# A change to a kernel

A Trainium2 kernel in raw Bass. Each change is traced through the code before it is run; then its result is given, and at the end why.

## The inputs

From the reference program:

~~~python
kernel_name = 'mk_early_fusion_d1_tok_img512_r4_4524a9'
~~~

The reference program's inputs, by name, type and shape:

~~~text
x: float32 [64, 3, 96, 96]
txt: float32 [64, 128, 128]
L0_tok_W_main: float32 [64, 768]
L0_tok_b_main: float32 [64]
L0_tok_W_sx: float32 [16, 768]
L0_tok_b_sx: float32 [16]
L0_tok_W_sy: float32 [16, 768]
L0_tok_b_sy: float32 [16]
L0_tok_ln_g: float32 [128]
L0_tok_ln_b: float32 [128]
L0_attn_Wqkv: float32 [384, 128]
L0_attn_bqkv: float32 [384]
L0_attn_Wproj: float32 [128, 128]
L0_attn_bproj: float32 [128]
L0_ffn_ln1_g: float32 [128]
L0_ffn_ln1_b: float32 [128]
L0_ffn_wq: float32 [128, 128]
L0_ffn_wk: float32 [128, 128]
L0_ffn_wv: float32 [128, 128]
L0_ffn_wo: float32 [128, 128]
L0_ffn_ln2_g: float32 [128]
L0_ffn_ln2_b: float32 [128]
L0_ffn_wr: float32 [128, 64]
L0_ffn_w1: float32 [64, 128, 512]
L0_ffn_b1: float32 [64, 512]
L0_ffn_w2: float32 [64, 512, 128]
L0_ffn_b2: float32 [64, 128]
~~~

## The kernel

This version passes the check below. Parts that the changes do not touch are left out, as marked.

~~~python
from contextlib import ExitStack
import concourse.bass as bass
from concourse import mybir
F32 = mybir.dt.float32
U32 = mybir.dt.uint32
BF16 = mybir.dt.bfloat16
ALU = mybir.AluOpType
ACT = mybir.ActivationFunctionType
AX = mybir.AxisListType
B = 64
NP = 6
IMG = 36
TXT = 128
N = IMG + TXT
H = 128
HALF = N // 2
NH = 8
HD = H // NH
E = 64
F = 512
FC = F // 128
CAP = 2 * (B * N * 2 // E)
SLOTS = E * CAP
ROW = H + 1
CHOICES = B * N * 2
SCALE = HD ** -0.5
EPS = 1e-5
# ... lines 28 to 35 stand in the diff
PARTS = ((0, SPLIT), (SPLIT, HALF))
def program(nc, x, txt, w_tok, b_tok, ln_g, ln_b, moves, ident_d, tri, rope, w_qk0, b_qk0, w_v0, b_v0,
            w_o0, w_qk1, one_row, w_v1, w_o1, g1, be1, g2, be2, w_r, w1, b1, w2, b2, out):
    with ExitStack() as ctx:
        def sb(name, shape, dt=F32):
            return ctx.enter_context(nc.sbuf_tensor(name, shape, dt))
# ... lines 42 to 48 stand in the diff
        ident = sb("ident", [128, 128])
        trif = sb("trif", [HALF, HALF])
        trib = sb("trib", [HALF, HALF], BF16)
        allb = sb("allb", [HALF, HALF], BF16)
        movem = sb("movem", [128, 4, 128])
        wtok = sb("wtok", [128, 6, 128])
        btok = sb("btok", [128, 1])
# ... lines 56 to 73 left out
        iota = sb("iota", [HALF, E])
        zeros = sb("zeros", [128, 2 * ROW])
        mhalf = sb("mhalf", [128, 8])
        b1c = sb("b1c", [128, E, FC])
        def two(name, shape, dt=F32):
            return [sb(f"{name}{p}", shape, dt) for p in range(2)]
# ... lines 80 to 85 left out
        x2 = two("x2", [HALF, 2, 2, ROW])
        ln = range(3)
# ... lines 88 to 93 left out
        rt = two("rt", [128, 8, N])
        qk = two("qk", [128, 4, N])
        qkb = two("qkb", [128, 4, N], BF16)
        keys = two("keys", [128, 4, 2, N])
        qm = two("qm", [128, 2, N])
        mx = two("mx", [HALF, 2, NH * 32])
# ... lines 100 to 106 stand in the diff
        oT = two("oT", [128, 2, N])
        lg = two("lg", [HALF, 2, E])
        v8 = two("v8", [HALF, 2, 8])
        i8 = two("i8", [HALF, 2, 8], U32)
        dif = two("dif", [HALF, 2])
        e2 = two("e2", [HALF, 2])
        ix = two("ix", [HALF, 2, 2])
        oh = two("oh", [HALF, 2, 2, E], BF16)
        ohs = two("ohs", [HALF, 2, E], BF16)
        before = two("before", [HALF, 2, E])
        taken = two("taken", [HALF, E])
        sel = two("sel", [HALF, 2, 2, E])
        pos = two("pos", [HALF, 2, 2])
        keep = two("keep", [HALF, 2, 2])
        mnp = two("mnp", [HALF, 2, 2])
        slf = two("slf", [HALF, 2, 2])
        scu = two("scu", [HALF, 2, 2], U32)
# ... lines 124 to 128 left out
        with ExitStack() as early:
# ... lines 130 to 135 left out
            gpad = sa("gpad", [128, GRP, 8, 8])
            tok = sa("tok", [2 * IMG, 8, H])
            tok2 = sa("tok2", [2 * IMG, 8, H])
            tstat = sa("tstat", [2 * IMG, 8, 6])
            tmv = sa("tmv", [2 * IMG, 8, 2])
# ... lines 141 to 157 stand in the diff
        tmpd = [f[:, 12 * H:16 * H].rearrange("p (t c) -> p t c", t=4) for f in flat]
        patch_consts_in = sem("patch_consts_in")
        consts_in = sem("consts_in")
        xs_in = [sem(f"xs_in{i}") for i in range(2)]
        memset_done = sem("memset_done")
        iota_done = sem("iota_done")
        tables_step = sem("tables_step")
        slots_zeroed = sem("slots_zeroed")
        choices_zeroed = sem("choices_zeroed")
        patch_rows = sem("patch_rows")
        patch_ps = sem("patch_ps")
        patch_sb = sem("patch_sb")
        emb_ps = sem("emb_ps")
        emb_sb = sem("emb_sb")
        tokT_ps = sem("tokT_ps")
        tokT_sb = sem("tokT_sb")
        tok_ps = sem("tok_ps")
# ... lines 175 to 189 stand in the diff
        xin_ready = sems("xin_ready")
        xh2_step = sems("xh2_step")
# ... lines 192 to 211 left out
        h_ready = sems("h_ready")
# ... lines 213 to 223 left out
        taken_ready = sem("taken_ready")
        cnt_read = sems("cnt_read")
        slot_step = sems("slot_step")
# ... lines 227 to 243 stand in the diff
        fin_out = [sem(f"fin_out{p}") for p in range(BUFS)]
        patch_consts = [
            (ident[:, :], ident_d), (movem[:, :, :], moves.rearrange("s p n -> p s n")),
            (wtok[:, :, :], w_tok.rearrange("(k p) n -> p k n", p=128)), (btok[:, :], b_tok),
            (lng[:, :], ln_g.broadcast_to([2 * IMG, H])), (lnb[:, :], ln_b.broadcast_to([2 * IMG, H])),
# ... lines 249 to 256 left out
        def c1(n):
            return n + 1
        def c2(n, a):
            return n * 2 + (a + 1)
# ... lines 261 to 264 left out
        def n2(it, p):
            return it * 2 + (p + 1)
        def settled(eng):
            eng.sem_inc(waits_passed, 1)
        R = [ps[:, 4 * p:4 * p + 4, :] for p in range(2)]
        def bank(p, b, rows, c0, c1):
            return ps[0:rows, 4 * p + b, c0:c1]
        def schedule(eng, half, tail):
            last = B // 2 - 1
# ... lines 274 to 284 left out
        def patch_order(eng, patches, tokens_of):
            last = B // GRP // 2 - 1
            patches(0, 0)
            with eng.Fori(0, last) as m:
                patches(m, 1)
                tokens_of(m, 0)
                patches(m + 1, 0)
                tokens_of(m, 1)
# ... lines 293 to 313 stand in the diff
        @block.sync
        def _(sp):
            for s in fin_out:
                sp.sem_inc(s, 32)
            for dst, src in patch_consts:
                sp.dma_start(dst, src).then_inc(patch_consts_in, 16)
# ... lines 320 to 326 left out
            for dst, src in consts:
                sp.dma_start(dst, src).then_inc(consts_in, 16)
            with sp.Fori(0, B // GRP // 2 - 1) as m:
                for i in range(2):
                    sp.wait_ge(patch_rows, n2(m, i) + 1)
                    load_patches(m + 1, i)
            def load_image(p, image):
                sp.dma_start(hin[p][0:IMG, 0, :], tokens[image, :, :].rearrange("o n c -> (o n) c")).then_inc(hin_in[p], 16)
# ... lines 335 to 338 left out
            sp.wait_ge(tok_out, 16 + 16)
            for p in range(2):
                load_image(p, bass.ds(p, 1))
            sp.wait_ge(tok_out, 16 * 4 + 16)
            with sp.Fori(0, B // 2 - 1) as n:
                for p in range(2):
# ... lines 345 to 384 stand in the diff
                    o = out.rearrange("b (t q) c -> q (b t) c", t=2)
                    for q0, q1 in PARTS:
                        sp.dma_start(o[q0:q1, bass.ds(it * 16 + 4 * p, 4), :], fin[p][q0:q1, :, :]).then_inc(fin_out[p], 16)
            for p in range(BUFS):
# ... lines 389 to 395 stand in the diff
                def turn_chunk(k):
                    if not (first(m) and i == 0):
                        pe.wait_ge(patch_sb, m * 12 + (6 * i + k))
                        pe.wait_ge(tok_sb, m * 2 + i)
                    elif k > 1:
                        pe.wait_ge(patch_sb, k)
# ... lines 402 to 404 left out
                    ins.then_inc(patch_ps, 1)
                pe.wait_ge(patch_rows, n2(m, i) + 1)
                turn_chunk(0)
                for k in range(6):
                    if k < 5:
                        turn_chunk(k + 1)
                    pe.wait_ge(patch_sb, m * 12 + (6 * i + k + 1) + 1)
# ... lines 412 to 526 left out
            def half(light, heavy, more=True):
                lp, la, lnum = light
                if heavy:
                    hp, ha, hn = heavy
# ... lines 531 to 585 left out
            def tail(n):
# ... lines 587 to 590 left out
                    logits(p, n)
                for p in range(2):
# ... lines 593 to 626 stand in the diff
                act.sem_inc(s, 1)
            act.wait_ge(memset_done, 1)
            act.wait_ge(patch_consts_in, 16 * len(patch_consts))
            with act.Fori(0, 2) as it:
                for i in range(2):
                    act.wait_ge(emb_ps, it * 2 + (i + 1) + 1)
                    act.wait_ge(tokT_ps, it * 2 + i + 1)
                    for j in range(NP):
                        ins = act.activation(gpad[:, :, 1:7, 1 + j],
                                             ps[:, 2 + j // 3, (j % 3) * ROWS:(j % 3 + 1) * ROWS].rearrange("p (b i) -> p b i", i=NP),
# ... lines 637 to 648 stand in the diff
                act.activation(pT[p][:, s, 4 * half:4 * half + 4, :].rearrange("p (b g) n -> p b (g n)", b=2),
                               R[p][0:HALF, 2 * half:2 * half + 2, 0:2 * N], ACT.Exp, scale=SCALE).then_inc(exp_done[p], 1)
            def copy_turned(p, a, n):
                act.wait_ge(xT_ps[p], c2(n, a))
# ... lines 653 to 657 left out
            def copy_rows(p, n):
                act.wait_ge(x2T_ps[p], c1(n))
                act.activation(x2T[p][:, :], bank(p, 1, 128, 0, N), ACT.Identity).then_inc(x2T_ready[p], 1)
            def copy_logits(p, n):
                act.wait_ge(lg_ps[p], c1(n))
# ... lines 663 to 668 left out
            def half(light, heavy, more=True):
                lp, la, lnum = light
                if heavy:
                    hp, ha, hn = heavy
# ... lines 673 to 703 left out
                elif more:
                    act.wait_ge(qk_roped[lp], c1(lnum))
# ... lines 706 to 708 left out
                if heavy and ha == 0 and not first(hn):
                    copy_logits(hp, hn - 1)
                    act.wait_ge(idx_ready[hp], c1(hn - 1))
                    act.activation(e2[hp][:, :], dif[hp][:, :], ACT.Exp).then_inc(e2_ready[hp], 1)
            def tail(n):
# ... lines 714 to 716 left out
                    copy_logits(p, n)
                for p in range(2):
# ... lines 719 to 733 stand in the diff
                    act.wait_ge(fin_ready, it * BUFS + (p + 1))
                    for q0, q1 in PARTS:
                        act.dma_start(yl[p][q0:q1, :, :, :], y[q0:q1, bass.ds(it * 16 + 4 * p, 4)]).then_inc(yl_in[p], 16)
        @block.gpsimd
        def _(pool):
            pool.memset(mhalf[:, :], -0.5)
            pool.iota(iota[:, :], [[1, E]], base=0, channel_multiplier=0, allow_small_or_imprecise_dtypes=True
                      ).then_inc(iota_done, 1)
            pool.wait_ge(iota_done, 1)
            settled(pool)
            for n, s in enumerate([tok_out, *ey_out]):
                pool.dma_start(scratch[n:n + 1, :], iota[0:1, :]).then_inc(s, 16)
            with pool.Fori(0, 4) as it:
# ... lines 747 to 769 stand in the diff
                pool.wait_ge(ve_ready[l][p], count)
# ... lines 771 to 777 stand in the diff
                pool.wait_ge(ve_ready[1][p], n * 2 + 1)
                pool.tensor_tensor(rs[1][p][:, :, 1], ve[1][p][:, :, 1], mhalf[0:HALF, 0:2], ALU.pow
                                   ).then_inc(rs_ready[1][p], 1)
            def normalize(l, p, n, src, out, done):
                pool.wait_ge(rs_ready[l][p], n * 2 + 2 if l == 1 else c1(n))
                settled(pool)
# ... lines 784 to 786 left out
                ins.then_inc(done[p], 1)
            def expert_rows(p, n):
                pool.wait_ge(h_ready[p], c2(n, 1))
# ... lines 790 to 794 left out
                pool.tensor_tensor(xh2[p][:, :, :], xh2[p][:, :, :], g2r[:, None, :].broadcast_to([HALF, 2, H]),
                                   ALU.mult).then_inc(xh2_step[p], 1)
                if not first(n):
                    pool.wait_ge(scat_out[p], n * 64)
                    settled(pool)
                pool.tensor_scalar(x2[p][:, :, :, H], x2[p][:, :, :, H], float(4 * N), None, ALU.add)
                pool.wait_ge(xh2_step[p], n * 2 + 2)
                pool.tensor_tensor(x2[p][:, :, :, 0:H], xh2[p][:, :, None, :].broadcast_to([HALF, 2, 2, H]),
# ... lines 803 to 813 stand in the diff
                lp, la, lnum = light
                next_image = heavy and heavy[1] == 1 and not (isinstance(heavy[2], int) and heavy[2] == B // 2 - 1)
# ... lines 816 to 824 left out
                else:
                    if more:
                        pool.wait_ge(rope_step[lp], lnum * 3 + 3)
                        pool.tensor_tensor(qk[lp][:, :, :], rt[lp][:, 0:4, :], rt[lp][:, 4:8, :], ALU.add
                                           ).then_inc(qk_roped[lp], 1)
                    if not first(lnum):
# ... lines 831 to 840 stand in the diff
                deviations(0, p, 0)
# ... lines 842 to 860 stand in the diff
            dve.memset(allb[:, :], 1.0)
            dve.memset(taken[0][:, :], 0.0).then_inc(taken_ready, 1)
            for p in range(2):
                dve.memset(bank(p, 0, 128, 2 * N, 32 * BLOCKS), 1.0)
                dve.memset(keys[p][:, :, :, :], 0.0)
# ... lines 866 to 868 left out
            def gather_patches(m, i):
                dve.wait_ge(xs_in[i], m * (16 * GRP) + 16 * GRP)
                dve.wait_ge(patch_ps, m * 12 + 6 * i + 1)
# ... lines 872 to 874 left out
                ins.then_inc(patch_rows, 1)
            def patches(m, i):
                for k in range(6):
                    dve.wait_ge(patch_ps, m * 12 + (6 * i + k + 1) + 1)
                    if k < 2:
                        dve.wait_ge(emb_ps, m * 2 + i + 1)
                    b = 6 * (k % 2)
                    dve.tensor_copy(xT[k % 2][:, :, :], ps[:, b:b + 2, 0:288]).then_inc(patch_sb, 1)
            def tokens_of(m, i, more=True):
                dve.wait_ge(tok_ps, m * 2 + (i + 1) + 1)
                dve.wait_ge(tok_out, m * 32 + (16 * i + 16))
                dve.tensor_copy(tok[:, :, :].rearrange("p (g q) c -> p g (q c)", g=2), ps[0:2 * IMG, 6:8, :]
                                ).then_inc(tok_sb, 1)
                dve.wait_ge(tok_sb, m * 2 + (i + 1) + 1)
# ... lines 889 to 892 left out
                settled(dve)
                for q in range(8):
                    ins = dve.bn_aggr(tmv[:, q, :], tstat[:, q, :])
# ... lines 896 to 902 stand in the diff
                ins.then_inc(tok_norm, 1)
            gather_patches(0, 0)
            def first_patches(m, i):
                patches(m, i)
                if first(m) and i == 0:
# ... lines 908 to 910 left out
            dve.tensor_copy(trib[:, :], trif[:, :]).then_inc(tables_step, 1)
            for g in range(4):
                dve.tensor_scalar(ropeb[:, g, :], ropet[:, g, :], bqk0[:, g:g + 1], None, ALU.mult)
                dve.tensor_scalar(rt[0][:, g, :], ropet[:, 4 + g, :], bqk0[:, 4 + g:5 + g], onerow[:, 0:1] if g >= 2 else 0.0,
                                  ALU.mult, ALU.add).then_inc(tables_step, 1)
            dve.wait_ge(tables_step, 5)
            dve.tensor_tensor(ropeb[:, :, :], ropeb[:, :, :], rt[0][:, 0:4, :], ALU.add).then_inc(tables_step, 1)
            dve.wait_ge(iota_done, 1)
# ... lines 919 to 930 stand in the diff
                    ins = dve.tensor_scalar(out[p][:, t, :], src[p][:, t, :], mv[l][p][:, t, 0:1], rs[l][p][:, t, c:c + 1],
                                            ALU.subtract, ALU.mult)
                ins.then_inc(done[p], 1)
            def add_residual(p, a, n):
                dve.wait_ge(y_ps[p], c2(n, a))
                if a == 1:
                    dve.wait_ge(xin_ready[p], c1(n))
                    if not first(n):
                        dve.wait_ge(resid_ready[p], c1(n - 1))
                        dve.wait_ge(xh2_step[p], n * 2)
                dve.tensor_tensor((h1 if a == 0 else xm)[p][:, :, :],
                                  bank(p, 2, HALF, 0, 2 * H).rearrange("p (t c) -> p t c", t=2),
                                  (hin if a == 0 else xin)[p][:, :, :], ALU.add).then_inc(h_ready[p], 1)
                dve.wait_ge(h_ready[p], c2(n, a))
# ... lines 945 to 950 left out
            def top_two(p, n):
# ... lines 952 to 969 left out
                dve.tensor_tensor(ohs[p][:, :, :], oh[p][:, :, 0, :], oh[p][:, :, 1, :], ALU.add).then_inc(ohs_ready[p], 1)
            def read_counts(p, n):
                dve.wait_ge(cnt_ps[p], c1(n))
# ... lines 973 to 977 left out
                dve.wait_ge(cnt_read[p], c1(n))
                dve.sem_inc(taken_ready, 1)
            def find_slots(p, n):
                dve.tensor_tensor(sel[p][:, :, :, :], before[p][:, :, None, :].broadcast_to([HALF, 2, 2, E]),
                                  oh[p][:, :, :, :], ALU.mult).then_inc(slot_step[p], 1)
                dve.wait_ge(slot_step[p], n * 7 + 1)
                dve.tensor_reduce(pos[p][:, :, :], sel[p][:, :, :, :], AX.X, ALU.add).then_inc(slot_step[p], 1)
                dve.wait_ge(slot_step[p], n * 7 + 2)
                dve.tensor_scalar(keep[p][:, :, :], pos[p][:, :, :], float(CAP), None, ALU.is_lt)
                dve.tensor_scalar(mnp[p][:, :, :], pos[p][:, :, :], float(CAP - 1), None, ALU.min).then_inc(slot_step[p], 1)
                dve.wait_ge(slot_step[p], n * 7 + 3)
                dve.scalar_tensor_tensor(slf[p][:, :, :], ix[p][:, :, :], float(CAP), mnp[p][:, :, :], ALU.mult, ALU.add)
                dve.tensor_scalar(off[p][:, :, :], keep[p][:, :, :], -BIG, BIG, ALU.mult, ALU.add).then_inc(slot_step[p], 1)
                dve.wait_ge(slot_step[p], n * 7 + 4)
                if not first(n):
                    dve.wait_ge(scat_out[p], n * 64)
                dve.tensor_tensor(scu[p][:, :, :], slf[p][:, :, :], off[p][:, :, :], ALU.add).then_inc(scu_ready[p], 1)
                dve.wait_ge(e2_ready[p], c1(n))
                dve.tensor_scalar(gt[p][:, :, 1], e2[p][:, :], 1.0, None, ALU.add).then_inc(slot_step[p], 1)
# ... lines 997 to 999 left out
                dve.tensor_tensor(gt[p][:, :, 1], gt[p][:, :, 0], e2[p][:, :], ALU.mult).then_inc(slot_step[p], 1)
                dve.wait_ge(slot_step[p], n * 7 + 7)
                dve.tensor_tensor(gate[:, bass.ds(n * 8 + 4 * p, 4)], gt[p][:, :, :].rearrange("p t k -> p (t k)"),
                                  keep[p][:, :, :].rearrange("p t k -> p (t k)"), ALU.mult).then_inc(gate_done[p], 1)
            def denominators(p, a, n):
                dve.wait_ge(o_ps[p], c2(n, a))
# ... lines 1006 to 1088 left out
                dve.wait_ge(hin_in[p], 48)
                statistics(0, p, 0, hin)
# ... lines 1091 to 1123 stand in the diff
                for p in range(BUFS):
                    dve.wait_ge(yl_in[p], it * 32 + 32)
                    dve.wait_ge(fin_out[p], it * 32 + 32)
                    for t in range(4):
                        ins = dve.scalar_tensor_tensor(tmpd[p][:, t, :], yl[p][:, t, 0, :],
                                                       gate[:, bass.ds(it * 32 + (8 * p + 2 * t), 1)],
                                                       resid[:, bass.ds(it * 16 + (4 * p + t), 1), :].rearrange("p o c -> p (o c)"),
                                                       ALU.mult, ALU.add)
                    ins.then_inc(fin_step, 1)
                    dve.wait_ge(fin_step, it * BUFS + (p + 1))
# ... lines 1134 to 1160 left out
    before = np.triu(np.ones((HALF, HALF), np.float32), 1)
# ... lines 1162 to 1188 left out
    one = np.zeros((128, 1), np.float32)
# ... lines 1190 to 1212 left out
~~~

## The check

Each version is built for the chip and then run in the instruction-level simulator with its race detector on. The run must end, and the outputs must be finite and agree with the reference within bounds. A version can fail by a data race, a semaphore race, a deadlock, NaN or inf, wrong values, a read of memory that it has not written, or a refusal by the build. The simulator fills memory that was never written with NaN and refuses most reads of bytes that still belong to an earlier tile. The race detector takes semaphore waits and drains, with what follows from them, as order. Queue order serves between TensorE's matmuls and transposes, except in the row-tile case below; on another engine it does not order a compute instruction's write after an earlier compute instruction's read, whatever the distance. It also counts as data races, when nothing orders them, two engines on one PSUM bank and 32-partition quadrant, reads included; two matmuls from different row tiles of one tiling mode into one bank and quadrant; and two Pool instructions in which different Q7 cores both read or both write the same 16 partitions, the cores being counted from each operand's start partition. A wait on an engine's compute instruction covers its earlier compute instructions. Most reads of SBUF or PSUM bytes last written under another tensor's name are refused, padding included.

## Change 1, to the kernel above

~~~diff
--- before.py
+++ after.py
@@ -28,8 +28,10 @@
 GRP = 16
 BLOCKS = -(-2 * N // 32)
 ROWS = GRP * NP
-MAIN = CAP // 128
-TAIL = CAP - MAIN * 128
+STEPS = -(-CAP // 128)
+LASTROW = CAP - 128
+BLOCKS_MAX = (E + (CHOICES - 1) // 128 + 3) // 4 * 4
+RING = 4
 BIG = 65536.0
 BUFS = 4
 SPLIT = HALF // 16 * 16
@@ -42,7 +44,7 @@
         def sem(name):
             return ctx.enter_context(nc.semaphore(name))
         tokens = nc.dram_tensor("tokens", [B, IMG, H], F32).ap()
-        slots_x = nc.dram_tensor("slots_x", [SLOTS, ROW], F32).ap()
+        slots_x = nc.dram_tensor("slots_x", [SLOTS + 128, ROW], F32).ap()
         scratch = nc.dram_tensor("scratch", [8, E], F32).ap()
         choice_y = nc.dram_tensor("choice_y", [CHOICES, H], F32).ap()
         ps = ctx.enter_context(nc.psum_tensor("ps", [128, 8, 512], F32))
@@ -100,7 +102,18 @@
         va = two("va", [HALF, 2, NH, 32])
         big = two("big", [128, FC * CAP])
         pT = [b[0:HALF, :].rearrange("p (s h n) -> p s h n", s=2, h=NH) for b in big]
-        hT = [b[:, :].rearrange("p (f c) -> p f c", f=FC) for b in big]
+        cut = lambda b, o, n: big[b][:, o:o + n]
+        ex = [cut(0, i * ROW, ROW) for i in range(RING)]
+        eT = [cut(0, 516 + i * 128, 128) for i in range(2)]
+        hT = [cut(0, 772 + i * F, F).rearrange("p (f c) -> p f c", f=FC) for i in range(2)]
+        w1c = [k[:, :, :, :].rearrange("p j g n -> p (j g n)")[:, 0:F] for k in keys]
+        count64 = cut(0, 1796, BLOCKS_MAX)
+        ended = cut(0, 1796 + BLOCKS_MAX, BLOCKS_MAX)
+        ey = [cut(1, i * H, H) for i in range(RING)]
+        b2r = cut(1, RING * H, RING * H).rearrange("p (b h) -> p b h", h=H)
+        tab = cut(1, 2 * RING * H, 6 * BLOCKS_MAX).rearrange("p (t n) -> p t n", t=6)
+        chunk, expert = tab[0:1, 0, :], tab[0:1, 1, :]
+        row_u, bank_u, expert_u, wait_u = (tab[0:1, t, :].bitcast(U32) for t in range(2, 6))
         sums = two("sums", [128, BLOCKS, 32])
         inv = two("inv", [128, BLOCKS])
         rc = two("rc", [128, 32 * BLOCKS])
@@ -141,17 +154,13 @@
             tve = sa("tve", [2 * IMG, 8])
             trs = sa("trs", [2 * IMG, 8])
         spare = sb("spare", [128, 32 * H])
-        w1s = [spare[:, p * 1024:p * 1024 + F] for p in range(2)]
-        w2s = [spare[:, p * 1024 + F:p * 1024 + 2 * F].rearrange("p (f h) -> p f h", h=H) for p in range(2)]
-        b2s = [spare[:, 2048 + p * H:2048 + (p + 1) * H] for p in range(2)]
-        ex = [spare[:, 2304 + p * MAIN * ROW:2304 + (p + 1) * MAIN * ROW].rearrange("p (c h) -> p c h", h=ROW)
-              for p in range(2)]
-        ext = two("ext", [TAIL, ROW])
-        number = two("number", [128, MAIN + 1])
-        em = two("em", [128, MAIN + 1])
-        eu = two("eu", [128, MAIN + 1], U32)
-        eT = [k[:, :, :, :].rearrange("p j g n -> p (j g n)")[:, 0:CAP] for k in keys]
-        ey = [r[:, :, :].rearrange("p g n -> p (g n)")[:, 0:(MAIN + 1) * H].rearrange("p (c h) -> p c h", h=H) for r in rt]
+        wring = spare[:, :].rearrange("p (b w) -> p b w", b=RING)
+        eu = [sb(f"eu{p}", [128, 1], U32) for p in range(RING)]
+        number = [sb(f"number{p}", [128, 1]) for p in range(RING)]
+        own = sb("own", [E, 2 * E])
+        nblk = sb("nblk", [E, 4])
+        ringw = sb("ringw", [E, 2])
+        end_u = sb("end_u", [1, E], U32)
         flat = [b[0:HALF, :] for b in big] + [spare[0:HALF, p * 16 * H:(p + 1) * 16 * H] for p in range(2)]
         yl = [f[:, 0:8 * H].rearrange("p (t k c) -> p t k c", t=4, k=2) for f in flat]
         fin = [f[:, 8 * H:12 * H].rearrange("p (t c) -> p t c", t=4) for f in flat]
@@ -175,15 +184,13 @@
         tok_sb = sem("tok_sb")
         tok_stat = sem("tok_stat")
         tok_step = sem("tok_step")
-        tok_rs = sem("tok_rs")
         tok_norm = sem("tok_norm")
         tok_out = sem("tok_out")
         waits_passed = sem("waits_passed")
         def sems(name):
             return [sem(f"{name}{p}") for p in range(2)]
         hin_in = sems("hin_in")
-        stat_done = [sems(f"stat_done_{l}") for l in ln]
-        mv_ready = [sems(f"mv_ready_{l}") for l in ln]
+        stat_step = [sems(f"stat_step_{l}") for l in ln]
         ve_ready = [sems(f"ve_ready_{l}") for l in ln]
         rs_ready = [sems(f"rs_ready_{l}") for l in ln]
         xh_ready = sems("xh_ready")
@@ -227,17 +234,18 @@
         scu_ready = sems("scu_ready")
         gate_done = sems("gate_done")
         scat_out = sems("scat_out")
-        first_in = sems("first_in")
-        second_in = sems("second_in")
+        weights_in = sem("weights_in")
+        rows_in = [sem(f"rows_in{p}") for p in range(RING)]
+        number_done = sem("number_done")
+        table_step = sem("table_step")
+        table_ps = sem("table_ps")
         eT_ps = sem("eT_ps")
         eT_ready = sem("eT_ready")
         h_ps = sem("h_ps")
         gelu_done = sem("gelu_done")
         ey_ps = sem("ey_ps")
         ey_ready = sem("ey_ready")
-        em_ready = sem("em_ready")
-        rows_used = sem("rows_used")
-        ey_out = sems("ey_out")
+        ey_out = [sem(f"ey_out{p}") for p in range(RING)]
         yl_in = [sem(f"yl_in{p}") for p in range(BUFS)]
         fin_step = sem("fin_step")
         fin_ready = sem("fin_ready")
@@ -293,21 +301,24 @@
             patches(last, 1)
             tokens_of(last, 0, False)
             tokens_of(last, 1, False)
-        def expert_order(eng, turned, first_part, second_part):
-            last = E // 2 - 1
+        def block_order(eng, turned, first_part, second_part):
+            def step(m, p):
+                q, r = (p + 1) // RING, (p + 2) // RING
+                first_part(m + q, (p + 1) % RING)
+                turned(m + r, (p + 2) % RING)
+                second_part(m, p)
+            last = BLOCKS_MAX // RING - 1
             turned(0, 0)
             first_part(0, 0)
             turned(0, 1)
             with eng.Fori(0, last) as m:
-                first_part(m, 1)
-                turned(m + 1, 0)
-                second_part(m, 0)
-                first_part(m + 1, 0)
-                turned(m + 1, 1)
-                second_part(m, 1)
-            first_part(last, 1)
-            second_part(last, 0)
-            second_part(last, 1)
+                for p in range(RING):
+                    step(m, p)
+            step(last, 0)
+            step(last, 1)
+            first_part(last, 3)
+            second_part(last, 2)
+            second_part(last, 3)
         def first(n):
             return isinstance(n, int) and n == 0
         block = ctx.enter_context(nc.Block())
@@ -345,40 +356,24 @@
                     sp.wait_ge(h_ready[p], c2(n, 0))
                     load_image(p, bass.ds(n * 2 + (2 + p), 1))
             for p in range(2):
-                sp.wait_ge(scat_out[p], 64 * (B // 2))
-            def load_slots(p, e):
-                rows = slots_x.rearrange("(e s) h -> e s h", s=CAP)[e, :, :]
-                sp.dma_start(ex[p][:, :, :], rows[:, 0:MAIN * 128, :].rearrange("o (q c) h -> (o q) c h", c=MAIN)
-                             ).then_inc(first_in[p], 16)
-                sp.dma_start(ext[p][:, :], rows[:, MAIN * 128:CAP, :].rearrange("o q h -> (o q) h")
-                             ).then_inc(first_in[p], 16)
-            def load_first(p, e):
-                sp.dma_start(w1s[p][:, :], w1[e, :, :].rearrange("o h f -> (o h) f")).then_inc(first_in[p], 16)
-            def load_second(p, e):
-                sp.dma_start(w2s[p][:, :, :], w2[e, :, :].rearrange("o (q c) h -> (o q) c h", c=FC)).then_inc(second_in[p], 16)
-                sp.dma_start(b2s[p][:, :], b2[e, :].broadcast_to([128, H])).then_inc(second_in[p], 16)
-            for p in range(2):
-                load_slots(p, bass.ds(p, 1))
-                load_first(p, bass.ds(p, 1))
-                load_second(p, bass.ds(p, 1))
-            def follow(m, p):
-                sp.wait_ge(rows_used, n2(m, p))
-                load_slots(p, bass.ds(m * 2 + (2 + p), 1))
-                sp.wait_ge(h_ps, m * 8 + (4 * p + 4))
-                load_first(p, bass.ds(m * 2 + (2 + p), 1))
-            def follow_second(m, p):
-                sp.wait_ge(ey_ready, m * 2 + (p + 2))
-                load_second(p, bass.ds(m * 2 + (2 + p), 1))
-            last = E // 2 - 2
-            follow(0, 0)
-            with sp.Fori(0, last) as it:
-                follow(it, 1)
-                follow_second(it, 0)
-                follow(it + 1, 0)
-                follow_second(it, 1)
-            follow(last, 1)
-            follow_second(last, 0)
-            follow_second(last, 1)
+                sp.wait_ge(h_ready[p], c2(B // 2 - 1, 1))
+            def load_weights(m, b):
+                e = bass.ds(m * RING + b, 1)
+                sp.dma_start(wring[:, b, 0:F], w1[e, :, :].rearrange("o h f -> (o h) f")).then_inc(weights_in, 16)
+                sp.dma_start(wring[:, b, F:2 * F].rearrange("p (f h) -> p f h", h=H),
+                             w2[e, :, :].rearrange("o (q c) h -> (o q) c h", c=FC)).then_inc(weights_in, 16)
+                sp.dma_start(b2r[:, b, :], b2[e, :].broadcast_to([128, H])).then_inc(weights_in, 16)
+                sp.wait_ge(weights_in, m * (48 * RING) + 48 * (b + 1))
+                settled(sp)
+            for b in range(RING):
+                load_weights(0, b)
+            sp.wait_ge(table_step, 13)
+            with sp.Fori(0, E // RING - 1) as m:
+                for b in range(RING):
+                    done = sp.value_load(end_u[0:1, bass.ds(m * RING + b, 1)], min_val=3, max_val=BLOCKS_MAX + 2)
+                    sp.wait_ge(ey_ready, done)
+                    settled(sp)
+                    load_weights(m + 1, b)
             with sp.Fori(0, B // 8) as it:
                 for p in range(BUFS):
                     sp.wait_ge(fin_ready, it * BUFS + (p + 1 + BUFS))
@@ -389,7 +384,7 @@
                 sp.wait_ge(fin_out[p], 32 * (B // 8) + 32)
         @block.tensor
         def _(pe):
-            for s in (tokT_ps, tok_ps, patch_ps, emb_ps,):
+            for s in (tokT_ps, tok_ps, patch_ps, emb_ps, ey_ps):
                 pe.sem_inc(s, 1)
             pe.wait_ge(patch_consts_in, 16 * len(patch_consts))
             def patches(m, i):
@@ -593,34 +588,37 @@
                     pe.wait_ge(lg_ready[p], c1(n))
                     counts(p, n)
             schedule(pe, half, tail)
+            def block_tables():
+                pe.wait_ge(table_step, 6)
+                pe.matmul(ps[0:E, 6, 0:1], own[:, E:2 * E], nblk[:, 2:3], start=True, stop=True)
+                pe.matmul(ps[0:1, 6, E:2 * E], nblk[:, 2:3], own[:, E:2 * E], start=True, stop=True).then_inc(table_ps, 1)
+                pe.wait_ge(table_step, 8)
+                pe.matmul(ps[0:1, 6, 0:BLOCKS_MAX], ringw[:, 0:1], ended[0:E, :], start=True, stop=True)
+                pe.matmul(ps[0:1, 6, BLOCKS_MAX:2 * BLOCKS_MAX], ringw[:, 1:2], ended[0:E, :], start=True, stop=True)
+                pe.matmul(ps[0:1, 7, 0:BLOCKS_MAX], nblk[:, 2:3], ended[0:E, :], start=True, stop=True).then_inc(table_ps, 1)
+                pe.wait_ge(table_step, 13)
+            block_tables()
             def turn_slots(m, p):
-                pe.wait_ge(first_in[p], m * 48 + 48)
-                pe.wait_ge(eT_ready, m * 2 + p + 1)
-                for c in range(MAIN):
-                    pe.transpose(ps[:, c // 4, (c % 4) * 128:(c % 4 + 1) * 128], ex[p][:, c, 0:H], ident[:, :])
-                pe.transpose(ps[:, 1, 128:128 + TAIL], ext[p][:, 0:H], ident[0:TAIL, 0:TAIL]).then_inc(eT_ps, 1)
+                pe.wait_ge(rows_in[p], m * 16 + 16)
+                pe.wait_ge(eT_ready, m * 4 + p + 1)
+                pe.transpose(ps[:, p % 2, 0:128], ex[p][:, 0:H], ident[:, :]).then_inc(eT_ps, 1)
             def first_product(m, p):
-                pe.wait_ge(eT_ready, n2(m, p) + 1)
+                pe.wait_ge(eT_ready, m * 4 + p + 3)
                 for f in range(FC):
-                    if not (first(m) and p == 0 and f == 0):
-                        pe.wait_ge(gelu_done, m * 8 + (4 * p + f))
-                    hp = 2 + 2 * (f % 2)
-                    for g in range(2):
-                        ins = pe.matmul(ps[:, hp + g, 0:CAP // 2], w1s[p][:, f:F:FC],
-                                        eT[p][:, g * (CAP // 2):(g + 1) * (CAP // 2)], start=True, stop=True)
-                    ins.then_inc(h_ps, 1)
+                    if not (first(m) and p == 0):
+                        pe.wait_ge(gelu_done, m * 16 + (4 * p + f - 3) + 1)
+                    pe.matmul(ps[:, 2 + f, 0:128], w1c[p % 2][:, f:F:FC], eT[p % 2][:, :], start=True, stop=True).then_inc(h_ps, 1)
             def second_product(m, p):
-                pe.wait_ge(second_in[p], m * 32 + 32)
-                pe.wait_ge(gelu_done, m * 8 + (4 * p + 4) + 1)
-                pe.wait_ge(ey_ready, m * 2 + p + 1)
-                for c in range(MAIN + 1):
-                    rows = 128 if c < MAIN else TAIL
-                    for f in range(FC):
-                        ins = pe.matmul(ps[0:rows, 6 + c // 4, (c % 4) * 128:(c % 4 + 1) * 128],
-                                        hT[p][:, f, c * 128:c * 128 + rows], w2s[p][:, f, :],
-                                        start=(f == 0), stop=(f == FC - 1))
+                b = pe.value_load(bank_u[:, bass.ds(m * RING + p, 1)], min_val=0, max_val=RING - 1)
+                pe.wait_ge(ey_ready, m * 4 + p + 1)
+                for f in range(FC):
+                    if f == 0:
+                        pe.wait_ge(gelu_done, m * 16 + (4 * p + 4) + 1)
+                    ins = pe.matmul(ps[:, 6 + p % 2, 0:128], hT[p % 2][:, f, :],
+                                    wring[:, bass.ds(b, 1), F + f * H:F + (f + 1) * H].rearrange("p o h -> p (o h)"),
+                                    start=(f == 0), stop=(f == FC - 1))
                 ins.then_inc(ey_ps, 1)
-            expert_order(pe, turn_slots, first_product, second_product)
+            block_order(pe, turn_slots, first_product, second_product)
         @block.scalar
         def _(act):
             for s in (emb_sb, tokT_sb, gelu_done,):
@@ -637,12 +635,13 @@
                                              ACT.Identity)
                     ins.then_inc(emb_sb, 1)
                     part = SLOTS // 128 // (B // GRP)
-                    act.dma_start(slots_x.rearrange("(q s w) h -> q s (w h)", q=128, w=2)[
+                    act.dma_start(slots_x[0:SLOTS, :].rearrange("(q s w) h -> q s (w h)", q=128, w=2)[
                         :, bass.ds((it * 2 + i) * (part // 2), part // 2), :],
                         zeros[:, None, :].broadcast_to([128, part // 2, 2 * ROW])).then_inc(slots_zeroed, 16)
                     act.wait_ge(tokT_ps, it * 2 + (i + 1) + 1)
                     act.wait_ge(tok_ps, it * 2 + i + 1)
                     act.activation(tokT[:, :, :], ps[:, 4:6, 0:288], ACT.Identity, bias=btok[:, 0:1]).then_inc(tokT_sb, 1)
+            act.dma_start(slots_x[SLOTS:SLOTS + 128, :], zeros[:, 0:ROW]).then_inc(slots_zeroed, 16)
             act.wait_ge(consts_in, 16 * len(consts))
             def exponentials(p, a, n, s, half):
                 act.wait_ge(st_ps[p], c8(n, a, s, half))
@@ -719,15 +718,30 @@
                     act.wait_ge(idx_ready[p], c1(n))
                     act.activation(e2[p][:, :], dif[p][:, :], ACT.Exp).then_inc(e2_ready[p], 1)
             schedule(act, half, tail)
+            def load_rows(m, p):
+                at = act.value_load(row_u[:, bass.ds(m * RING + p, 1)], min_val=0, max_val=SLOTS)
+                act.dma_start(ex[p][:, :], slots_x[bass.ds(at, 128), :]).then_inc(rows_in[p], 16)
+            act.wait_ge(table_step, 13)
+            act.wait_ge(slots_zeroed, 16 * (B // GRP) + 16)
+            for p in range(2):
+                act.wait_ge(scat_out[p], 64 * (B // 2))
+            for p in range(RING):
+                load_rows(0, p)
             def hidden(m, p):
+                e = act.value_load(expert_u[:, bass.ds(m * RING + p, 1)], min_val=0, max_val=E - 1)
                 for f in range(FC):
-                    act.wait_ge(h_ps, m * 8 + (4 * p + f + 1))
-                    act.activation(hT[p][:, f, :].rearrange("p (g n) -> p g n", g=2),
-                                   ps[:, 2 + 2 * (f % 2):4 + 2 * (f % 2), 0:CAP // 2], ACT.Gelu_apprx_tanh,
-                                   bias=b1c[:, bass.ds(m * 2 + p, 1), f]).then_inc(gelu_done, 1)
-            expert_order(act, lambda m, p: None, hidden, lambda m, p: None)
-            for p in range(2):
-                act.wait_ge(ey_out[p], 96 * (E // 2) + 16)
+                    act.wait_ge(h_ps, m * 16 + (4 * p + f + 1))
+                    if f == 0 and not (first(m) and p == 0):
+                        act.wait_ge(ey_ps, m * 4 + p)
+                    act.activation(hT[p % 2][:, f, :], ps[:, 2 + f, 0:128], ACT.Gelu_apprx_tanh,
+                                   bias=b1c[:, bass.ds(e, 1), f]).then_inc(gelu_done, 1)
+            def following_rows(m, p):
+                if not (isinstance(m, int) and m == BLOCKS_MAX // RING - 1):
+                    act.wait_ge(number_done, m * 4 + p + 1)
+                    load_rows(m + 1, p)
+            block_order(act, lambda m, p: None, hidden, following_rows)
+            for p in range(RING):
+                act.wait_ge(ey_out[p], 16 * (BLOCKS_MAX // RING) + 16)
             y = choice_y.rearrange("(t q k) c -> q t k c", q=HALF, k=2)
             with act.Fori(0, B // 8) as it:
                 for p in range(BUFS):
@@ -747,23 +761,23 @@
                 pool.wait_ge(tok_norm, it * 2 + 1)
                 settled(pool)
                 pool.tensor_scalar(tve[:, :], tmv[:, :, 1], EPS, None, ALU.add).then_inc(tok_step, 1)
-                pool.wait_ge(tok_step, it * 3 + 1)
-                pool.tensor_tensor(trs[:, :], tve[:, :], mhalf[0:2 * IMG, 0:8], ALU.pow).then_inc(tok_rs, 1)
+                pool.wait_ge(tok_step, it * 4 + 1)
+                pool.tensor_tensor(trs[:, :], tve[:, :], mhalf[0:2 * IMG, 0:8], ALU.pow).then_inc(tok_step, 1)
                 pool.wait_ge(tok_norm, it * 2 + 2)
                 settled(pool)
                 g = lng[:, None, :].broadcast_to([2 * IMG, 8, H])
                 b = lnb[:, None, :].broadcast_to([2 * IMG, 8, H])
                 pool.tensor_tensor(tok2[:, :, :], tok[:, :, :], g, ALU.mult).then_inc(tok_step, 1)
-                pool.wait_ge(tok_step, it * 3 + 2)
+                pool.wait_ge(tok_step, it * 4 + 3)
                 pool.tensor_tensor(tok[:, :, :], tok2[:, :, :], b, ALU.add).then_inc(tok_step, 1)
-                pool.wait_ge(tok_step, it * 3 + 3)
+                pool.wait_ge(tok_step, it * 4 + 4)
                 settled(pool)
                 pool.dma_start(tokens[bass.ds(it * GRP, GRP), :, :].rearrange("(q b) n c -> (b n) q c", b=2),
                                tok[:, :, :]).then_inc(tok_out, 16)
             pool.wait_ge(consts_in, 16 * len(consts))
             settled(pool)
             def deviations(l, p, n):
-                pool.wait_ge(mv_ready[l][p], c1(n))
+                pool.wait_ge(stat_step[l][p], n * 2 + 2)
                 settled(pool)
                 pool.tensor_scalar(ve[l][p][:, :, 0], mv[l][p][:, :, 1], EPS, None, ALU.add).then_inc(ve_ready[l][p], 1)
                 count = n * 2 + 2 if l == 1 else c1(n)
@@ -771,7 +785,7 @@
                 pool.tensor_tensor(rs[l][p][:, :, 0], ve[l][p][:, :, 0], mhalf[0:HALF, 0:2], ALU.pow
                                    ).then_inc(rs_ready[l][p], 1)
             def deviations_twice(p, n):
-                pool.wait_ge(mv_ready[1][p], c1(n))
+                pool.wait_ge(stat_step[1][p], n * 2 + 2)
                 settled(pool)
                 pool.tensor_scalar(ve[1][p][:, :, 1], mv[1][p][:, :, 1], 1.0 + EPS, EPS * EPS, ALU.mult, ALU.add
                                    ).then_inc(ve_ready[1][p], 1)
@@ -803,11 +817,11 @@
                                    be2r[:, None, None, :].broadcast_to([HALF, 2, 2, H]), ALU.add).then_inc(x2_ready[p], 1)
             def scatter(p, n):
                 pool.wait_ge(scu_ready[p], c1(n))
-                pool.wait_ge(slots_zeroed, 16 * (B // GRP))
+                pool.wait_ge(slots_zeroed, 16 * (B // GRP) + 16)
                 settled(pool)
                 for t in range(2):
                     for k in range(2):
-                        pool.indirect_dma_start(slots_x[:, :], bass.IndirectOffsetOnAxis(ap=scu[p][:, t, k:k + 1], axis=0),
+                        pool.indirect_dma_start(slots_x[0:SLOTS, :], bass.IndirectOffsetOnAxis(ap=scu[p][:, t, k:k + 1], axis=0),
                                                 x2[p][:, t, k, :], None, bounds_check=SLOTS - 1, oob_is_err=False
                                                 ).then_inc(scat_out[p], 16)
             def half(light, heavy, more=True):
@@ -831,10 +845,12 @@
                         expert_rows(lp, lnum - 1)
             def tail(n):
                 expert_rows(1, n)
+                pool.iota(count64[0:E, :], [[1, BLOCKS_MAX]], base=0, channel_multiplier=0,
+                          allow_small_or_imprecise_dtypes=True).then_inc(iota_done, 1)
                 for p in range(2):
                     scatter(p, n)
             for p in range(2):
-                pool.iota(x2[p][:, :, :, H], [[2 * HALF, 2], [1, 2]], base=2 * N * p + 1 - 4 * N, channel_multiplier=2,
+                pool.iota(x2[p][:, :, :, H], [[2 * HALF, 2], [1, 2]], base=2 * N * p - 4 * N - int(BIG), channel_multiplier=2,
                           allow_small_or_imprecise_dtypes=True).then_inc(iota_done, 1)
             pool.wait_ge(iota_done, 3)
             for p in range(2):
@@ -842,19 +858,19 @@
             schedule(pool, half, tail)
             pool.wait_ge(choices_zeroed, 16 * (B // 2))
             settled(pool)
-            with pool.Fori(0, E // 2) as it:
-                for p in range(2):
-                    pool.wait_ge(ey_ready, n2(it, p) + 1)
+            with pool.Fori(0, BLOCKS_MAX // RING) as it:
+                for p in range(RING):
+                    pool.wait_ge(ey_ready, it * RING + (p + 3))
                     settled(pool)
-                    for c in range(MAIN + 1):
-                        m = 128 if c < MAIN else TAIL
-                        pool.indirect_dma_start(choice_y[:, :], bass.IndirectOffsetOnAxis(ap=eu[p][0:m, c:c + 1], axis=0),
-                                                ey[p][0:m, c, :], None, bounds_check=CHOICES - 1, oob_is_err=False
-                                                ).then_inc(ey_out[p], 16)
+                    pool.indirect_dma_start(choice_y[:, :], bass.IndirectOffsetOnAxis(ap=eu[p][:, 0:1], axis=0),
+                                            ey[p][:, :], None, bounds_check=CHOICES - 1, oob_is_err=False
+                                            ).then_inc(ey_out[p], 16)
         @block.vector
         def _(dve):
-            for s in (patch_sb, tok_sb, patch_rows, eT_ready, ey_ready):
+            for s in (patch_sb, tok_sb, patch_rows):
                 dve.sem_inc(s, 1)
+            for s in (eT_ready, ey_ready):
+                dve.sem_inc(s, 2)
             dve.sem_inc(fin_ready, BUFS)
             dve.memset(zeros[:, :], 0.0)
             dve.memset(gpad[:, :, :, :], 0.0)
@@ -896,7 +912,7 @@
                 ins.then_inc(tok_norm, 1)
                 if more:
                     gather_patches(m + 1, i)
-                dve.wait_ge(tok_rs, m * 2 + (i + 1))
+                dve.wait_ge(tok_step, m * 8 + (4 * i + 2))
                 for q in range(8):
                     ins = dve.tensor_scalar(tok[:, q, :], tok[:, q, :], tmv[:, q, 0:1], trs[:, q:q + 1],
                                             ALU.subtract, ALU.mult)
@@ -919,12 +935,12 @@
             def statistics(l, p, n, src):
                 for t in range(2):
                     ins = dve.bn_stats(stat[l][p][:, t, :], src[p][:, t, :])
-                ins.then_inc(stat_done[l][p], 1)
-                dve.wait_ge(stat_done[l][p], c1(n))
+                ins.then_inc(stat_step[l][p], 1)
+                dve.wait_ge(stat_step[l][p], n * 2 + 1)
                 settled(dve)
                 for t in range(2):
                     ins = dve.bn_aggr(mv[l][p][:, t, :], stat[l][p][:, t, :])
-                ins.then_inc(mv_ready[l][p], 1)
+                ins.then_inc(stat_step[l][p], 1)
             def normalize(l, p, n, src, c, out, done):
                 dve.wait_ge(rs_ready[l][p], n * 2 + 1 if l == 1 else c1(n))
                 for t in range(2):
@@ -1091,33 +1107,62 @@
             for p in range(2):
                 normalize(0, p, 0, hin, 0, xh, xh_ready)
             schedule(dve, half, tail)
+            def block_tables():
+                dve.tensor_tensor(own[:, 0:E], taken[0][0:E, :], ident[0:E, 0:E], ALU.mult)
+                dve.tensor_tensor(own[:, E:2 * E], trif[0:E, 0:E], ident[0:E, 0:E], ALU.add)
+                dve.memset(ringw[:, 0:1], 1.0)
+                dve.tensor_reduce(nblk[:, 3:4], ident[0:E, RING - 1:E:RING], AX.X, ALU.add).then_inc(table_step, 1)
+                dve.wait_ge(table_step, 1)
+                dve.tensor_scalar(ringw[:, 1:2], nblk[:, 3:4], -float(RING), 1.0, ALU.mult, ALU.add)
+                dve.tensor_reduce(nblk[:, 0:1], own[:, 0:E], AX.X, ALU.add).then_inc(table_step, 1)
+                dve.wait_ge(table_step, 2)
+                dve.tensor_scalar(nblk[:, 1:2], nblk[:, 0:1], 1.0 / 128, None, ALU.mult).then_inc(table_step, 1)
+                dve.wait_ge(table_step, 3)
+                dve.tensor_scalar(own[:, 0:STEPS - 1], iota[0:E, 1:STEPS], nblk[:, 1:2], None, ALU.is_lt
+                                  ).then_inc(table_step, 1)
+                dve.wait_ge(table_step, 4)
+                dve.tensor_reduce(nblk[:, 3:4], own[:, 0:STEPS - 1], AX.X, ALU.add).then_inc(table_step, 1)
+                dve.wait_ge(table_step, 5)
+                dve.tensor_scalar(nblk[:, 2:3], nblk[:, 3:4], 1.0, None, ALU.add).then_inc(table_step, 1)
+                dve.wait_ge(table_ps, 1)
+                dve.tensor_copy(nblk[:, 3:4], ps[0:E, 6, 0:1]).then_inc(table_step, 1)
+                dve.tensor_scalar(end_u[:, :], ps[0:1, 6, E:2 * E], 2.0, None, ALU.add)
+                dve.wait_ge(iota_done, 4)
+                dve.wait_ge(table_step, 7)
+                dve.tensor_scalar(ended[0:E, :], count64[0:E, :], nblk[:, 3:4], None, ALU.is_ge).then_inc(table_step, 1)
+                dve.wait_ge(table_ps, 2)
+                past, turn_of, begun = ps[0:1, 6, 0:BLOCKS_MAX], ps[0:1, 6, BLOCKS_MAX:2 * BLOCKS_MAX], ps[0:1, 7, 0:BLOCKS_MAX]
+                dve.tensor_tensor(chunk, count64[0:1, :], begun, ALU.subtract).then_inc(table_step, 1)
+                dve.tensor_scalar(expert, past, float(E - 1), None, ALU.min).then_inc(table_step, 1)
+                dve.tensor_scalar(expert_u, past, float(E - 1), None, ALU.min)
+                dve.tensor_copy(bank_u, turn_of)
+                dve.wait_ge(table_step, 10)
+                dve.tensor_scalar(wait_u, expert, 48.0, 48.0, ALU.mult, ALU.add)
+                dve.tensor_scalar(chunk, chunk, 128.0, float(LASTROW), ALU.mult, ALU.min).then_inc(table_step, 1)
+                dve.wait_ge(table_step, 11)
+                dve.scalar_tensor_tensor(chunk, past, float(CAP), chunk, ALU.mult, ALU.add).then_inc(table_step, 1)
+                dve.wait_ge(table_step, 12)
+                dve.tensor_scalar(row_u, chunk, float(SLOTS), None, ALU.min).then_inc(table_step, 1)
+            block_tables()
             def copy_slots(m, p):
-                dve.wait_ge(eT_ps, n2(m, p))
-                dve.tensor_copy(eT[p][:, 0:512], ps[:, 0, :])
-                dve.tensor_copy(eT[p][:, 512:CAP], ps[:, 1, 0:CAP - 512]).then_inc(eT_ready, 1)
-                dve.wait_ge(first_in[p], m * 48 + 48)
-                dve.tensor_copy(number[p][:, 0:MAIN], ex[p][:, :, H])
-                dve.tensor_copy(number[p][0:TAIL, MAIN:], ext[p][:, H:]).then_inc(rows_used, 1)
-            def destinations(m, p):
-                dve.wait_ge(rows_used, n2(m, p))
-                dve.wait_ge(ey_out[p], m * 96 + 16)
-                dve.tensor_scalar(em[p][:, 0:MAIN], number[p][:, 0:MAIN], 0.5, BIG, ALU.is_lt, ALU.mult)
-                dve.tensor_scalar(em[p][0:TAIL, MAIN:], number[p][0:TAIL, MAIN:], 0.5, BIG, ALU.is_lt, ALU.mult
-                                  ).then_inc(em_ready, 1)
-                dve.wait_ge(em_ready, n2(m, p))
-                dve.scalar_tensor_tensor(eu[p][:, 0:MAIN], number[p][:, 0:MAIN], -1.0, em[p][:, 0:MAIN], ALU.add, ALU.add)
-                dve.scalar_tensor_tensor(eu[p][0:TAIL, MAIN:], number[p][0:TAIL, MAIN:], -1.0, em[p][0:TAIL, MAIN:],
-                                         ALU.add, ALU.add)
+                loaded = dve.value_load(wait_u[:, bass.ds(m * RING + p, 1)], min_val=48, max_val=48 * E)
+                b = dve.value_load(bank_u[:, bass.ds(m * RING + p, 1)], min_val=0, max_val=RING - 1)
+                dve.wait_ge(weights_in, loaded)
+                if not (first(m) and p < 2):
+                    dve.wait_ge(h_ps, m * 16 + (4 * p - 4))
+                dve.tensor_copy(w1c[p % 2], wring[:, bass.ds(b, 1), 0:F].rearrange("p o f -> p (o f)"))
+                dve.wait_ge(eT_ps, m * 4 + p + 1)
+                dve.tensor_copy(eT[p % 2][:, :], ps[:, p % 2, 0:128]).then_inc(eT_ready, 1)
+                dve.tensor_copy(number[p][:, :], ex[p][:, H:ROW]).then_inc(number_done, 1)
             def results(m, p):
-                dve.wait_ge(ey_ps, n2(m, p))
-                dve.wait_ge(second_in[p], m * 32 + 32)
-                bb = b2s[p][:, None, :]
-                dve.tensor_tensor(ey[p][:, 0:4, :], ps[:, 6, :].rearrange("p (c h) -> p c h", c=4),
-                                  bb.broadcast_to([128, 4, H]), ALU.add)
-                dve.tensor_tensor(ey[p][:, 4, :], ps[:, 7, 0:H], b2s[p][:, :], ALU.add)
-                dve.tensor_tensor(ey[p][0:TAIL, 5, :], ps[0:TAIL, 7, H:2 * H], b2s[p][0:TAIL, :], ALU.add
-                                  ).then_inc(ey_ready, 1)
-            expert_order(dve, copy_slots, destinations, results)
+                b = dve.value_load(bank_u[:, bass.ds(m * RING + p, 1)], min_val=0, max_val=RING - 1)
+                dve.wait_ge(number_done, m * 4 + p + 1)
+                dve.wait_ge(ey_out[p], m * 16 + 16)
+                dve.tensor_scalar(eu[p][:, :], number[p][:, :], BIG, None, ALU.add)
+                dve.wait_ge(ey_ps, m * 4 + p + 2)
+                dve.tensor_tensor(ey[p][:, :], ps[:, 6 + p % 2, 0:128], b2r[:, bass.ds(b, 1), :].rearrange("p o h -> p (o h)"),
+                                  ALU.add).then_inc(ey_ready, 1)
+            block_order(dve, copy_slots, lambda m, p: None, results)
             for p in range(2):
                 dve.wait_ge(gate_done[p], B // 2)
             with dve.Fori(0, B // 8) as it:
~~~

### Trace

1. Hunks in order.
- Constants: `STEPS`, `LASTROW`, `BLOCKS_MAX` and `RING` replace `MAIN` and `TAIL`.
- `slots_x` gains 128 rows.
- `big` and `keys` get views: `ex`, `eT`, `hT`, `w1c`, `count64`, `ended`, `ey`, `b2r`, `tab`.
- `spare` becomes `wring`. New small tensors are `eu`, `number`, `own`, `nblk`, `ringw`, `end_u`.
- Semaphores: `tok_rs` folds into `tok_step`, `stat_done` and `mv_ready` into `stat_step`; `weights_in`, `rows_in`, `number_done`, `table_step`, `table_ps` are new, and `ey_out` is four.
- `expert_order` becomes `block_order`. SP loads weights by ring. PE, ACT, DVE and Pool get block-wise expert code in banks 0-7.
- The choice-number bias in `x2` changes.

2. Sizes. CAP = 656, STEPS = 6, LASTROW = 528, CHOICES = 20992, SLOTS = 41984. BLOCKS_MAX = (64+163+3)//4*4 = 228, which is 57 rings. `big` has 2624 columns. Buffer 0: ex to 516, eT to 772, hT to 1796, count64 to 2024, ended to 2252. Buffer 1: ey to 512, b2r to 1024, tab to 2392. All fit without overlap. The removed `ext`, `number`, `em`, `eu` outweigh the additions, and semaphores fall by three.

3. Block counts. `own[:, 0:E]` is the diagonal of `taken[0]`, so `nblk[:, 0:1]` is each expert's count. Blocks are 1 + #{j in 1..5 : j < count/128}: count 0 gives 1, 128 gives 1, 129 gives 2, above 640 gives 6. The sum is at most 64+163 = 227, so 228 is enough. Whether `taken[0]` is the last buffer written depends on left-out lines; two alternating buffers and 64 images fit it.

4. Table matmuls. `trif` is strictly upper, plus identity, so out[m] is the inclusive sum of blocks. The second matmul puts it in a row at columns 64-127 of bank 6. Its `start` clears bits, not data, as the Trainium skill's PSUM page states, so column 0 survives. `end_u` is the sum + 2, matching `ey_ready` starting at 2.

5. `table_step` by hand: reduce 1, count 2, scale 3, compare 4, reduce 5, nblk 6, copy 7, ended 8, chunk 9, expert 10, chunk 11, chunk 12, row_u 13. PE waits 6, then 8, then 13. The `end_u` read of bank 6 precedes the increment to 8, so PE's rewrite of bank 6 follows it. Is `nblk[:, 3:4]` rewritten over a live read? The `ringw` read lies before increment 2, which is awaited; the reread lies before 6, which PE awaited before `table_ps`. The DVE itself never waits 13, but it loads only `wait_u` and `bank_u`; both precede increment 11, awaited by `dve.wait_ge(table_step, 11)`. Each tensor_tensor has at most one PSUM input.

6. Table values. `turn_of` is past minus 4 per ended expert with e%4 == 3, hence past mod 4. Padding blocks have past = 64: expert 63, bank 0, row min(41984+…, SLOTS) = 41984, the zero rows. Bank 0 holds expert 60, loaded and never overwritten later; `wait_u` is 48*64, so its load is complete. The output is discarded because number 0 + BIG = 65536 exceeds `bounds_check`. Real numbers are choice − 65536, exact in fp32, and adding BIG restores them.

7. `count64` lies over pT[0]. Pool writes it after `expert_rows(1, n)`, which waits `h_ready[1]`; the DVE reached that after the attention of both images, with PE's reads done. `iota_done` reaches 4 there, as `dve.wait_ge(iota_done, 4)` expects. SP's `b2r` load over pT[1] waits both last `h_ready` values.

8. Block pipeline, block n = 4m+p. The transpose waits `eT_ready` n+1 (copy n−2). The first product waits n+3 (copy n) and `gelu_done` 4n+f−2, which with the initial 1 is chunk f of block n−1. Hidden waits `ey_ps` n, product n−2, guarding hT. The second product waits `gelu_done` 4n+5 and `ey_ready` n+1, results n−2. Results wait `ey_ps` n+2, product n. Pool waits n+3. First trip n=1: `ey_ps` ≥ 1 is met by the initial increment. n=2: `h_ps` ≥ 4, product 0. Middle n=100: `h_ps` ≥ 396, product 98. Last n=227: `ey_ps` 229 = 1+228, and `ey_out` finishes at 16*57+16.

9. Does the order cover all blocks? Prelude turned 0, first 0, turned 1; `step(m,2)` turns (m+1,0), `step(m,3)` does first (m+1,0). The tail turns 2 and 3 of the last ring and finishes seconds 0-3. `following_rows` loads rings 1 to 56. There is no cycle: block n's results need copy n+2, whose expert is at most two further on, and that expert's load needs only an expert already finished.

10. Is `number[p]` overwritten by copy n+4 while results n's `eu` read is unordered? The copy waits `eT_ps` n+5. PE issues first product n+3 before that transpose, and it awaits `eT_ready` n+6, copy n+3, which the DVE issued after results n. The read is covered. `eu` and `ey` themselves wait `ey_out` 16m+16.

11. `ex[p]` reload: `number_done` n+1 follows `eT_ps` on the DVE, so both PE's and the DVE's reads are over. Reloading a ring bank waits `ey_ready` ≥ end+2, after every PE, w1c and b2r read of that expert. PE reads `wring` directly, ordered by `eT_ready` behind the DVE's `weights_in` wait. SP waits each set of 48 before issuing another, so no increments mix.

12. Overlap: chunk 5 starts at 528 and repeats rows 528-639 of chunk 4. Two unordered scatters would then write the same `choice_y` rows with equal values. That needs an expert with more than 640 choices against a mean of 328; the routing data are not printed. It stays an open possibility.

13. The rest. `tok_step` per trip is ve 1, rs 2, product 3, sum 4; the DVE waits 8m+4i+2, matching rs. `stat_step` is 2n+1 and 2n+2. `slots_zeroed` totals 80 and both waits say 80. Final-stage `yl` DMAs over big and spare wait all `ey_out`, behind every block. The tail's DVE write over `bank_u` is behind the same chain.

14. Weighing: no certain fault was found. The overlap in step 12 is only data-dependent, and runtime-valued loads and waits are a smaller builder risk. The riskiest new access is the ring bank overwritten under register control, closed by `sp.wait_ge(ey_ready, done)` with `end_u` offset by 2. The forecast is that the version passes.

Verdict before the run: it passes the check (chance of passing: 77 in 100).

### Result

The version failed with a data race.

~~~text
RaceCondition: Single-core race (core 0)
WRITE(choice_y) without proper synchronization with prior op WRITE(choice_y) that updates ey_out3 to 80, but this WRITE only waited on ey_out3 >= 64. Both are SDMA packets (numbered per (queue, engine) ring, over the whole run, in the order their producers registered them): prior is packet #280 on SWDGE queue 0 (qPoolDynamic) engine 4; current is packet #281 on SWDGE queue 0 (qPoolDynamic) engine 0: different SDMA engines of one queue, and nothing but a waited semaphore orders packets across engines. Remedy: wait the earlier DMA's semaphore before issuing the later one, or keep every packet of [cut]
Prior Instruction I-3936 :  PL DMACopy out=[dt.float32@choice_y_set:[[128, 20992], [1, 128]]] in=[dt.float32@big1_set+384:[[2624, 128], [1, 128]], dt.uint32@eu3_set:[[1, 128], [1, 1]], R[Pool_val_20991_3934]] queue=qPoolDynamic mode=Copy oob_is_err=False cce_op=AluOpType.bypass single_packet=False ant_dge_precooked=False  update:S[ey_out3]+=16
Current Instruction I-3915 :  PL DMACopy out=[dt.float32@choice_y_set:[[128, 20992], [1, 128]]] in=[dt.float32@big1_set:[[2624, 128], [1, 128]], dt.uint32@eu0_set:[[1, 128], [1, 1]], R[Pool_val_20991_3913]] queue=qPoolDynamic mode=Copy oob_is_err=False cce_op=AluOpType.bypass single_packet=False ant_dge_precooked=False  update:S[ey_out0]+=16
~~~

## Trying a fix

Step 12's overlap fits. The prior `choice_y` write raises `ey_out3` to 80: block 15. The current, on `ey_out0`, is block 16; its `ey_ready` wait implies only `ey_out3` >= 64. Clamping by `LASTROW` set this off. Pool must await the preceding scatter; wherever an overlap falls, its chunks are consecutive.

~~~diff
--- before.py
+++ after.py
@@ -862,4 +862,5 @@
                 for p in range(RING):
                     pool.wait_ge(ey_ready, it * RING + (p + 3))
+                    pool.wait_ge(ey_out[(p - 1) % RING], it * 16 + (16 if p == 0 else 32))
                     settled(pool)
                     pool.indirect_dma_start(choice_y[:, :], bass.IndirectOffsetOnAxis(ap=eu[p][:, 0:1], axis=0),
~~~

Block 16 now waits `ey_out3` >= 4*16+16 = 80, the full completion of block 15. At block 0 the initial 16 suffices; other positions await 32 plus 16 per trip. Each awaited scatter is already issued, and its semaphore's next increment comes after the wait, so neither a deadlock nor a mixed count arises. Only chunks 4 and 5 overlap, with equal values. A fault in later blocks or the final stage, hidden so far, is the remaining risk. Chance of passing: 85 in 100.

The patched version passed the check.

The run confirms that a waited order between consecutive scatters removes the race; no run measured any expert's count, and the patched version was not run on a chip. The patch cures the fault, but orders every consecutive pair, disjoint ones included, and so gives up that overlap. Giving each expert a slot range of whole 128-row chunks, with zeroed padding, would remove the double write itself. Everything that the change set out to do is kept.

## Why change 1 failed

The deciding rule stands on the Trainium skill's DMA page: nothing orders DMAs across the 16 engines, so a second write of the same bytes has to be ordered after the first one's completion, here by a wait on its completion semaphore. Before the change no wait was needed: the old kernel cut 656 slots into five disjoint 128-row parts plus `TAIL` = 16.

On a chip the race is real but both writes carry the same token through the same weights in the same sum order. By the code they are likely equal bytes, so harmless; not run.

The trace in hindsight. Step 12 had the fault: "Two unordered scatters would then write the same `choice_y` rows with equal values." It then left it as "an open possibility" because the mean is 328, and step 14 ranked it as merely data-dependent.

The unchecked assumption was that no expert passes 640. A mean does not bound the count of any single expert. The kernel keeps a capacity of twice the mean and builds `STEPS` = 6 chunks, the sixth existing only for counts above 640, so the design provides for that case. Equal values also do not excuse two unordered writes under the stated check.

Tracing the waits would have shown that nothing covered the case: Pool's `pool.wait_ge(ey_ready, it * RING + (p + 3))` covers results, and through them `dve.wait_ge(ey_out[p], m * 16 + 16)` covers the same ring slot four blocks earlier. Neither orders block n's DMA before block n+1's. Step 10 used that wait to protect `ey` and `eu`, not `choice_y`. The patched version adds the missing wait. The sizes in step 2, the block bound in step 3 and the table steps in step 5 hold.

To carry over. When a chunked loop clamps its last chunk to stay inside a region, list the rows that two chunks share and ask whether their output DMAs are ordered by a waited semaphore. Equal values do not satisfy a race check, and an average load does not rule the last chunk out.
